# Half-by-half output products for all later units of the second expert layer, with a per-unit count of finished first halves

A Trainium2 kernel in raw Bass, reviewed for correctness before it was run.

## The reference

~~~python
import numpy as np
import jax
import jax.numpy as jnp
def _softmax(x, axis=-1):
    return jax.nn.softmax(x, axis=axis)
def _gelu(x):
    return jax.nn.gelu(x, approximate=True)
def _silu(x):
    return jax.nn.silu(x)
def _sigmoid(x):
    return jax.nn.sigmoid(x)
def _layernorm(x, axis=-1, eps=1e-05):
    m = jnp.mean(x, axis=axis, keepdims=True)
    v = jnp.var(x, axis=axis, keepdims=True)
    return (x - m) / jnp.sqrt(v + eps)
def _scatter_add(tgt, idx, src, axis=0):
    return tgt.at[idx].add(src)
def _segment_sum(src, seg, n):
    return jax.ops.segment_sum(src, seg, n)
kernel_name = 'mk_recurrent_d2_jaxref_r8_1112e0'
def setup_inputs(seed: int=0):
    np.random.seed(seed)
    _w = jnp.asarray
    def _L0_attn_setup():
        import jax, jax.numpy as jnp
        import numpy as np
        DIM = 128
        B, N = (8, 512)
        EPS = 1e-06
        key = jax.random.key(seed)
        k1, k2, k3, k4 = jax.random.split(key, 4)
        x = jax.random.normal(k1, (B, N, DIM), dtype=jnp.float32)
        s = 1.0 / np.sqrt(DIM)
        W_qkv = jax.random.uniform(k2, (3 * DIM, DIM), jnp.float32, -s, s)
        W_out = jax.random.uniform(k3, (DIM, DIM), jnp.float32, -s, s)
        b_out = jax.random.uniform(k4, (DIM,), jnp.float32, -s, s)
        return {'x': x, 'W_qkv': W_qkv, 'W_out': W_out, 'b_out': b_out}
    _L0_attn_in = _L0_attn_setup()
    def _L0_ffn_setup():
        import jax, jax.numpy as jnp
        import numpy as np
        NUM_EXPERTS = 8
        TOP_K = 2
        D_MODEL = 128
        EXPERT_CAP = 64
        B, S = (4, 256)
        key = jax.random.key(seed)
        ks = jax.random.split(key, 4)
        scale = 1.0 / np.sqrt(D_MODEL)
        x = jax.random.normal(ks[0], (B, S, D_MODEL), dtype=jnp.float32)
        gate_w = jax.random.normal(ks[1], (D_MODEL, NUM_EXPERTS), dtype=jnp.float32) * scale
        w1 = jax.random.normal(ks[2], (NUM_EXPERTS, D_MODEL, EXPERT_CAP), dtype=jnp.float32) * scale
        b1 = jnp.zeros((NUM_EXPERTS, EXPERT_CAP), dtype=jnp.float32)
        w2 = jax.random.normal(ks[3], (NUM_EXPERTS, EXPERT_CAP, D_MODEL), dtype=jnp.float32) * (1.0 / np.sqrt(EXPERT_CAP))
        b2 = jnp.zeros((NUM_EXPERTS, D_MODEL), dtype=jnp.float32)
        return {'x': x, 'gate_w': gate_w, 'w1': w1, 'b1': b1, 'w2': w2, 'b2': b2}
    _L0_ffn_in = _L0_ffn_setup()
    def _L1_attn_setup():
        import jax, jax.numpy as jnp
        import numpy as np
        B, S, D_IN, D_H = (8, 256, 128, 128)
        LR = 0.01
        key = jax.random.key(seed)
        ks = jax.random.split(key, 6)
        return {'in_seq': jax.random.normal(ks[0], (B, S, D_IN), jnp.float32), 'theta_K': jax.random.normal(ks[1], (D_H, D_IN), jnp.float32) * 0.02, 'theta_V': jax.random.normal(ks[2], (D_H, D_IN), jnp.float32) * 0.02, 'theta_Q': jax.random.normal(ks[3], (D_H, D_IN), jnp.float32) * 0.02, 'W0': jax.random.normal(ks[4], (D_H, D_H), jnp.float32) * 0.02, 'b0': jnp.zeros((D_H,), jnp.float32)}
    _L1_attn_in = _L1_attn_setup()
    def _L1_ffn_setup():
        import jax, jax.numpy as jnp
        import numpy as np
        B, S, D = (4, 256, 128)
        F = 512
        E = 8
        K = 2
        EPS = 1e-09
        key = jax.random.key(seed)
        ks = jax.random.split(key, 6)
        scale = 0.02
        return {'x': jax.random.normal(ks[0], (B, S, D), dtype=jnp.float32), 'Wg': jax.random.normal(ks[1], (D, E), dtype=jnp.float32) * scale, 'W1': jax.random.normal(ks[2], (E, D, F), dtype=jnp.float32) * scale, 'b1': jnp.zeros((E, F), dtype=jnp.float32), 'W2': jax.random.normal(ks[3], (E, F, D), dtype=jnp.float32) * scale, 'b2': jnp.zeros((E, D), dtype=jnp.float32)}
    _L1_ffn_in = _L1_ffn_setup()
    _d = {'L0_attn_x': _L0_attn_in['x'], 'L0_attn_W_qkv': _L0_attn_in['W_qkv'], 'L0_attn_W_out': _L0_attn_in['W_out'], 'L0_attn_b_out': _L0_attn_in['b_out'], 'L0_ffn_gate_w': _L0_ffn_in['gate_w'], 'L0_ffn_w1': _L0_ffn_in['w1'], 'L0_ffn_b1': _L0_ffn_in['b1'], 'L0_ffn_w2': _L0_ffn_in['w2'], 'L0_ffn_b2': _L0_ffn_in['b2'], 'L1_attn_theta_K': _L1_attn_in['theta_K'], 'L1_attn_theta_V': _L1_attn_in['theta_V'], 'L1_attn_theta_Q': _L1_attn_in['theta_Q'], 'L1_attn_W0': _L1_attn_in['W0'], 'L1_attn_b0': _L1_attn_in['b0'], 'L1_ffn_Wg': _L1_ffn_in['Wg'], 'L1_ffn_W1': _L1_ffn_in['W1'], 'L1_ffn_b1': _L1_ffn_in['b1'], 'L1_ffn_W2': _L1_ffn_in['W2'], 'L1_ffn_b2': _L1_ffn_in['b2']}
    _x0 = _d['L0_attn_x']
    _d['L0_attn_x'] = jax.random.normal(jax.random.fold_in(jax.random.key(seed), 1), (16, 256, 128), dtype=_x0.dtype)
    del _x0
    return _d
def reference(L0_attn_x, L0_attn_W_qkv, L0_attn_W_out, L0_attn_b_out, L0_ffn_gate_w, L0_ffn_w1, L0_ffn_b1, L0_ffn_w2, L0_ffn_b2, L1_attn_theta_K, L1_attn_theta_V, L1_attn_theta_Q, L1_attn_W0, L1_attn_b0, L1_ffn_Wg, L1_ffn_W1, L1_ffn_b1, L1_ffn_W2, L1_ffn_b2):
    def _L0_attn_ref(x, W_qkv, W_out, b_out):
        import jax, jax.numpy as jnp
        import numpy as np
        DIM = 128
        B, N = (8, 512)
        EPS = 1e-06
        qkv = jnp.einsum('bnd,ed->bne', x, W_qkv)
        q, k, v = jnp.split(qkv, 3, axis=-1)
        q = jax.nn.relu(q) + EPS
        k = jax.nn.relu(k) + EPS
        kv = jnp.einsum('bnd,bne->bde', k, v)
        z = 1.0 / (jnp.einsum('bnd,bd->bn', q, k.sum(axis=1)) + EPS)
        attn = jnp.einsum('bnd,bde,bn->bne', q, kv, z)
        return jnp.einsum('bne,fe->bnf', attn, W_out) + b_out
    def _L0_ffn_ref(x, gate_w, w1, b1, w2, b2):
        import jax, jax.numpy as jnp
        import numpy as np
        NUM_EXPERTS = 8
        TOP_K = 2
        D_MODEL = 128
        EXPERT_CAP = 64
        B, S = (4, 256)
        Bx, Sx, D = x.shape
        xt = x.reshape(-1, D)
        gates = jax.nn.softmax(xt @ gate_w, axis=-1)
        topk_g, topk_i = jax.lax.top_k(gates, TOP_K)
        tok_w = topk_g.sum(axis=-1)
        sel = (topk_i[:, :, None] == jnp.arange(NUM_EXPERTS)[None, None, :]).any(axis=1)
        h = jax.nn.gelu(jnp.einsum('nd,edh->enh', xt, w1) + b1[:, None, :], approximate=False)
        y = jnp.einsum('enh,ehd->end', h, w2) + b2[:, None, :]
        out = jnp.einsum('end,ne,n->nd', y, sel.astype(x.dtype), tok_w)
        return out.reshape(Bx, Sx, D)
    def _L1_attn_ref(in_seq, theta_K, theta_V, theta_Q, W0, b0):
        import jax, jax.numpy as jnp
        import numpy as np
        B, S, D_IN, D_H = (8, 256, 128, 128)
        LR = 0.01
        d_h = W0.shape[0]
        K = jnp.einsum('bsd,ed->bse', in_seq, theta_K)
        V = jnp.einsum('bsd,ed->bse', in_seq, theta_V)
        Q = jnp.einsum('bsd,ed->bse', in_seq, theta_Q)
        def step(carry, kvq):
            W, b = carry
            k, v, q = kvq
            pred = W @ k + b
            g = 2.0 / d_h * (pred - v)
            W = W - LR * jnp.outer(g, k)
            b = b - LR * g
            out = W @ q + b
            return ((W, b), out)
        def run_seq(k_s, v_s, q_s):
            _, ys = jax.lax.scan(step, (W0, b0), (k_s, v_s, q_s))
            return ys
        return jax.vmap(run_seq)(K, V, Q)
    def _L1_ffn_ref(x, Wg, W1, b1, W2, b2):
        import jax, jax.numpy as jnp
        import numpy as np
        B, S, D = (4, 256, 128)
        F = 512
        E = 8
        K = 2
        EPS = 1e-09
        logits = jnp.einsum('bsd,de->bse', x, Wg)
        P = jax.nn.softmax(logits, axis=-1)
        _, topk_idx = jax.lax.top_k(P, K)
        mask = jax.nn.one_hot(topk_idx, E, dtype=x.dtype).sum(-2)
        P_topk = P * mask
        P_norm = P_topk / (P_topk.sum(axis=-1, keepdims=True) + EPS)
        h = jax.nn.gelu(jnp.einsum('bsd,edf->ebsf', x, W1) + b1[:, None, None, :], approximate=False)
        y_e = jnp.einsum('ebsf,efd->ebsd', h, W2) + b2[:, None, None, :]
        y = jnp.einsum('ebsd,bse->bsd', y_e, P_norm)
        return y
    x = L0_attn_x
    xn = _layernorm(x, axis=-1)
    s = _L0_attn_ref(xn, L0_attn_W_qkv, L0_attn_W_out, L0_attn_b_out)
    g = _silu(_L0_ffn_ref(xn, L0_ffn_gate_w, L0_ffn_w1, L0_ffn_b1, L0_ffn_w2, L0_ffn_b2))
    x = x + s * g
    xn = _layernorm(x, axis=-1)
    s = _L1_attn_ref(xn, L1_attn_theta_K, L1_attn_theta_V, L1_attn_theta_Q, L1_attn_W0, L1_attn_b0)
    g = _silu(_L1_ffn_ref(xn, L1_ffn_Wg, L1_ffn_W1, L1_ffn_b1, L1_ffn_W2, L1_ffn_b2))
    x = x + s * g
    return x
_drawn_inputs = setup_inputs
def setup_inputs(seed=0):
    import zlib
    import numpy as np
    out = dict(_drawn_inputs(seed))
    spreads = {'L0_ffn_b1': (0.0, 0.8),
     'L0_ffn_b2': (0.0, 0.8),
     'L1_attn_b0': (0.0, 0.8),
     'L1_ffn_b1': (0.0, 0.8),
     'L1_ffn_b2': (0.0, 0.8)}
    factors = {'L0_attn_W_qkv': 8.0,
     'L0_attn_W_out': 8.0,
     'L0_attn_b_out': 3.683,
     'L0_ffn_gate_w': 3.938,
     'L0_ffn_w1': 3.876,
     'L0_ffn_w2': 3.561,
     'L1_attn_theta_K': 8.0,
     'L1_attn_theta_V': 8.0,
     'L1_attn_theta_Q': 8.0,
     'L1_attn_W0': 8.0,
     'L1_ffn_Wg': 8.0,
     'L1_ffn_W1': 8.0,
     'L1_ffn_W2': 8.0}
    for name, (base, spread) in spreads.items():
        noise = np.random.default_rng([zlib.crc32(name.encode()), seed]).standard_normal(out[name].shape)
        drawn = base * np.exp(spread * noise) if base else spread * noise
        out[name] = jnp.asarray(drawn.astype(out[name].dtype))
    for name, factor in factors.items():
        out[name] = (out[name] * factor).astype(out[name].dtype)
    return out
~~~

## The kernel before

This version passed the check below.

Parts that the change does not touch are left out, as marked.

~~~python
from contextlib import ExitStack
import concourse.bass as bass
from concourse import mybir
F32 = mybir.dt.float32
BF16 = mybir.dt.bfloat16
I32 = mybir.dt.int32
U32 = mybir.dt.uint32
ALU = mybir.AluOpType
ACT = mybir.ActivationFunctionType
AX = mybir.AxisListType
P = 128
LN_EPS = 1e-5
ATT_EPS = 1e-6
NORM_EPS = 1e-9
LR = 0.01
RSQRT_SEED = 0x5F3759DF
EXP_FLOOR = -87.0
HUGE = float(1 << 60)
TILES = 4
LEVELS = 7
BASE = 16
FIRST = BASE.bit_length() - 1
BLOCKS = P // BASE
DIAG = BASE * (BASE + 1)
TILE_ROOM = BLOCKS * BASE * (P + 1)
NEWTON = 3
HALVES = 2
UNIT = HALVES * P
RING = 4
ROW = P + 2
COL_ID, COL_W = P, P + 1
CHOICES = 2
ENDS = ((0, 1), (1, 2), (2, 4), (4, 6), (6, 7), (7, 8))
YBUFS = 4
SLOT = P // TILES
PARTS = 3
XBUFS = 5
HALF = P // 2
GATES_LAG = 2
FIRST_IDLE = 12
IDLE = 2
WIDE = (0, 1, 6, 7)
FIRST_X = 2
ROOTS_TO = {0: 1, 1: 3, 3: 8}
ORDER = (
# ... lines 46 to 94 left out
def two_block_kernel(nc, x, W_qkv, W_out, b_out, gate_w, w1_0, b1_0, w2_0, b2_0,
                     theta_K, theta_V, theta_Q, W0, b0, Wg, W1, b1, W2, b2, out):
    seqs, seq_len, D = x.shape
    E = gate_w.shape[1]
    HID0 = E * w1_0.shape[2]
    F = W1.shape[2]
# ... lines 101 to 104 left out
    JF = F // P
    HT = E * JF
    tokens = n_tiles * P
    REGION = tokens + UNIT
    MIN_UNITS = 3
    FIRST_UNITS = 1
    FIRST_ALL = FIRST_UNITS * E
    FILLINGS = 2 + RING
    GROUP_SENDS = 16 * CHOICES * TILES
    GW = TILES * P
    RATE = 2.0 * LR / D
    x_rows = x.rearrange("s (h p) d -> p (s h) d", p=P)
    out_rows = out.rearrange("s (h p) d -> p (s h) d", p=P)
    routed = nc.dram_tensor("routed", (E * REGION, ROW), F32, kind="Internal").ap()
    results = nc.dram_tensor("results", (CHOICES * tokens + (FILLINGS + YBUFS) * UNIT, D), F32, kind="Internal").ap()
    n_room = nc.dram_tensor("n_room", (TILES, TILE_ROOM), F32, kind="Internal").ap()
    inv_room = nc.dram_tensor("inv_room", (2, TILES, TILE_ROOM), F32, kind="Internal").ap()
    def whole_rows(room):
        return room[..., 0:P * P]
    def diagonal_blocks(room):
        return (room.rearrange("t (b x) -> (t b) x", b=BLOCKS)[:, 0:BASE * P]
                .rearrange("n (r c) -> n r c", c=P)[:, :, 0:BASE])
    ctx = ExitStack()
    with ctx:
        def sb(name, shape, dt=F32):
            return ctx.enter_context(nc.sbuf_tensor(name, shape, dt))
        def banks(name):
            return ctx.enter_context(nc.psum_tensor(name, [P, 2, 512], F32))
        def sem(name):
            return ctx.enter_context(nc.semaphore(name))
        x_all = sb("x_all", [P, n_tiles, D])
        w1_all = sb("w1_all", [P, E, F])
        w2_all = sb("w2_all", [P, HT, D])
        w1_l0 = sb("w1_l0", [P, E, HID0 // E])
        w2_l0 = sb("w2_l0", [P, J0, D])
# ... lines 140 to 188 left out
        GT = 2 * TILES
# ... lines 190 to 238 left out
        xuT = sb("xuT", [P, UNIT])
        h1T = sb("h1T", [P, JF, UNIT])
        yw = nat[:, 0:YBUFS * HALVES, :].rearrange("p (i a) d -> p i a d", i=YBUFS)
        yb = sb("yb", [P, HALVES, D])
# ... lines 243 to 246 left out
        def mix1(first, end):
            return w1_all[:, first:end, :].rearrange("p g (t d) -> p (g t) d", d=D)
        res_lower = [w1_all[:, g, :].rearrange("p (a d) -> p a d", d=D) for g in range(groups - 1)] + [nT[0][:, :, :]]
        res_higher = [w2_all[:, g * TILES:(g + 1) * TILES, :] for g in range(groups)]
        psA, psB, psC, psD = (banks(n) for n in ("psA", "psB", "psC", "psD"))
        def rank_bank(g):
            return (psC[:, 1, GW - (TILES + 1) * E:GW] if g == groups - 1 else psA[:, 1, P:P + (TILES + 1) * E])
        def sum_ps_of(g):
            return (psD, psA, psB, psC)[(g - 1) // 2][:, (g - 1) % 2, :]
        def tiles(ps, n=TILES):
            return ps.rearrange("p (t d) -> p t d", d=P)[:, 0:n, :]
        def pairs(ps):
            return ps[:, :, :].rearrange("p b (t d) -> p b t d", t=2)
        def by_pair(m):
            return m.rearrange("p (b t) d -> p b t d", b=2)
        x_in = [sem(f"x_in{i}") for i in range(3)]
        w_nat = sem("w_nat")
        w_small = sem("w_small")
        w_gates = sem("w_gates")
        w_b2 = sem("w_b2")
        w_l0 = sem("w_l0")
        w_l1 = sem("w_l1")
        consts = sem("consts")
        ident_in = sem("ident_in")
        b2_zeroed = sem("b2_zeroed")
        b2_ready = sem("b2_ready")
        pool_order = sem("pool_order")
        prep_ps = sem("prep_ps")
        prep_sb = sem("prep_sb")
        prep_dve = sem("prep_dve")
        dve_order = sem("dve_order")
        apart = sem("apart")
        table_ready = sem("table_ready")
        fill_in = sem("fill_in")
        prefilled = sem("prefilled")
        inv_zeroed = sem("inv_zeroed")
        n_out = sem("n_out")
        n_base_in = sem("n_base_in")
        inv_out = sem("inv_out")
        inv_in = sem("inv_in")
        half_ps = sem("half_ps")
        reach_ready = sem("reach_ready")
        sum_sb = sem("sum_sb")
        lower_in = [sem(f"lower_in{g}") for g in range(groups)]
        res_in = [sem(f"res_in{g}") for g in range(groups)]
        S = {n: sem(n) for n in (
            "roots0_ready", "roots1_ready", "xn0_ready", "xt0_ps", "xt0_ready", "v0_ps", "v0_ready", "lg0_read", "k0_ps", "k0_ready", "q0_ps",
            "q0_ready", "d_ready", "th_ready", "tanh_ready", "sel0_ready", "selb_ready", "tok_ready", "weights_ready",
            "kv0_ps", "kv0_ready", "selT_ps", "selT_ready", "att_ps", "z0_ready", "s0_raw", "s0_ready",
            "hid0_ps", "hg0_ready", "y0_ps", "gg0_ready", "silu0_ready", "x1_ready", "xn1_ready",
            "xt1_ps", "xt1_ready", "res_ps", "res_ready", "lg1_read", "rank_ps", "rank_read", "slots_ready",
            "copy_sent", "rows_sent", "rows_landed",
            "kT_ps", "kT_ready", "qT_ps", "qT_ready", "n_ps", "n_ready", "qk_ps", "qk_ready",
            "cross_ps", "cross_ready", "base_ready",
            *(f"xinv{lv}_ready" for lv in range(FIRST, LEVELS - 1)),
            *(f"xinvT{lv}_ready" for lv in range(FIRST, LEVELS)),
            *(f"join{lv}_ps" for lv in range(FIRST, LEVELS)),
            *(f"p{lv}_ps" for lv in range(FIRST, LEVELS)),
            *(f"p{lv}_ready" for lv in range(FIRST, LEVELS)),
            "xt_ps",
            "u1_ps", "u1_ready", "res2_ps", "res2_ready", "u2_ps", "u2_ready", "o_ps",
            "s1_ready",
            "unit_in",
            "ring_free",
            "xu_ready", "xuT_ps", "xuT_ready",
            "hid_ps",
            "gelu_ready",
            "h1_free",
            "yb_ready",
            "yw_ready",
            *(f"y_sent{i}" for i in range(YBUFS)),
            "y_landed",
            "sum_ps", "mix_ready", "silu1_ready", "x2_ready", "x_out",
        )}
        SEEDED = {"y_landed": YBUFS, "unit_in": 1, "ring_free": RING, "h1_free": JF,
                  "gelu_ready": JF, "yw_ready": HALVES}
        def wait_on(eng, name, value):
            eng.wait_ge(S[name], value + SEEDED.get(name, 0))
        def blocks(m, lv, odd):
            return m.rearrange("p t (n a b) -> p t n a b", a=2, b=1 << lv)[:, :, :, odd, :]
        def halves(ps, lv, odd, g):
            if g in WIDE:
                return blocks(tiles(ps), lv, odd)
            return packed(ps, lv)
        def packed(ps, lv):
            return ps[:, 0:TILES * HALF].rearrange("p (t n b) -> p t n b", t=TILES, b=1 << lv)
        assert J0 == 4 and BASE == 16 and LEVELS == 7 and E == 8
        def gate_tiles(p):
            first = 0 if p < groups else TILES
            return slice(first, GT if p >= GATES_LAG else TILES)
        def first_pass(eng, work, unit_work):
            for entry in ORDER:
                g, step = entry.split(" ", 1)
                if g == "U":
                    what, *k = step.split()
                    unit_work(what, *map(int, k))
                else:
                    work(step, int(g))
        def resid_banks(g):
            return psD if g < FIRST_X else psC if g == groups - 1 else psB
        MAX_UNITS = (CHOICES * tokens) // UNIT + MIN_UNITS * E
        def unit_bounds(eng, first=0, last=E + 1):
            eng.wait_ge(table_ready, 1)
            return [eng.value_load(table[0:1, e:e + 1], min_val=FIRST_ALL, max_val=MAX_UNITS)
                    for e in range(first, last)]
        def other_units(eng, bounds, hid, out, between=lambda: None):
            for e in range(E):
                hid(bounds[e], e)
# ... lines 355 to 358 left out
            between()
            out(bounds[E] - 1, E - 1, None)
        block = ctx.enter_context(nc.Block())
        @block.sync
        def _(sp):
# ... lines 364 to 399 left out
            def work(step, g):
# ... lines 401 to 408 left out
                elif step == "diag":
# ... lines 410 to 417 left out
                    elif g == 2:
                        sp.dma_start(w2_all[:, :, :], W2.rearrange("e f d -> (e f) d")
                                     .rearrange("(k p) d -> p k d", p=P)).then_inc(w_l1, 16)
                    elif g == 3:
# ... lines 422 to 470 left out
            def units_for(g, c):
                return sp.value_load(reach[0:1, 2 * g + c:2 * g + c + 1], min_val=FIRST_ALL, max_val=MAX_UNITS)
            sp.wait_ge(reach_ready, 1)
            for g in range(groups - 2):
# ... lines 475 to 497 left out
        def _(pool):
# ... lines 499 to 571 left out
            def work(step, g):
# ... lines 573 to 584 left out
                elif step.startswith("send"):
# ... lines 586 to 592 left out
                    for c in range(CHOICES):
                        pool.indirect_dma_start(
                            routed[:, :], bass.IndirectOffsetOnAxis(ap=slot[par][:, c, t:t + 1], axis=0),
                            send[par][:, c, t, :], None).then_inc(S["rows_sent"], 16)
            def send_results(u, buf):
                for a in range(HALVES):
                    wait_on(pool, "yw_ready", u * HALVES + a + 1)
                    pool.sem_inc(apart, 1)
                    pool.indirect_dma_start(
                        results[:, :], bass.IndirectOffsetOnAxis(ap=y_to[:, buf, a:a + 1], axis=0),
                        yw[:, buf, a, :], None).then_inc(S[f"y_sent{buf}"], 16)
                if not (isinstance(u, int) and u == 0):
                    pool.wait_ge(S[f"y_sent{(buf - 1) % YBUFS}"], (u - buf + (YBUFS if buf else 0)) * (16 * HALVES // YBUFS))
# ... lines 606 to 615 left out
            rounds_end = pool.value_load(table[0:1, 2 * E + 1:2 * E + 2], min_val=FIRST_ALL,
                                         max_val=MAX_UNITS + YBUFS - 1)
            assert FIRST_ALL % YBUFS == 0
            with pool.Fori(FIRST_ALL, rounds_end, YBUFS) as u:
                for buf in range(YBUFS):
                    send_results(u + buf if buf else u, buf)
# ... lines 622 to 630 left out
        def _(pe):
            mm = nc.tensor.matmul
            tr = nc.tensor.transpose
            def idle_products(n, to=psC[:, 1, 0:P]):
                for _ in range(n):
                    mm(to, ident[:, :], ident[:, :], start=True, stop=True)
# ... lines 637 to 645 left out
            tr(psD[:, 1, 3 * P:3 * P + HT + J0], b1_nat[:, :],
               ident[0:HT + J0, 0:HT + J0]).then_inc(prep_ps, 1)
            pe.sem_inc(S["h1_free"], SEEDED["h1_free"])
            def col(t):
                return slice(t * P, (t + 1) * P)
            def work(step, g):
                def ready(name, per=1, k=1):
# ... lines 653 to 660 left out
                elif step == "weights":
                    pe.wait_ge(prep_sb, 3)
                    mm(psC[:, 0, 0:P], nat[:, NAT_TQ, :], w0T, start=True, stop=True)
                    mm(psB[:, 1, 0:P], nat[:, NAT_TK, :], w0T, start=True, stop=True).then_inc(prep_ps, 1)
                elif step == "xt0":
# ... lines 666 to 779 left out
                elif step == "kT":
                    if g:
                        wait_on(pe, "cross_ready", g)
                    if g == groups - 1:
                        wait_on(pe, "res_ready", groups)
                        wait_on(pe, "lg1_read", groups)
                    mm(psC[:, 0, :], tkT, xT[:, :], start=True, stop=True).then_inc(S["kT_ps"], 1)
                elif step == "qT":
                    if g:
                        wait_on(pe, "qk_ready", g)
                    if g == groups - 1:
                        wait_on(pe, "rank_read", groups)
                    mm(psC[:, 1, :], tqT, xT[:, :], start=True, stop=True).then_inc(S["qT_ps"], 1)
                elif step == "gram_n":
                    ready("kT_ready")
                    for t in range(TILES):
                        last = mm(psC[:, 0, col(t)], kT[:, col(t)], kT[:, col(t)], start=True, stop=True)
                    last.then_inc(S["n_ps"], 1)
                elif step == "gram_q":
                    ready("kT_ready")
                    ready("qT_ready")
                    for t in range(TILES):
                        last = mm(psC[:, 1, col(t)], kT[:, col(t)], qT[:, col(t)], start=True, stop=True)
                    last.then_inc(S["qk_ps"], 1)
                elif step == "gram_x":
                    ready("n_ready")
                    for s in range(2):
                        a, b = col(2 * s), col(2 * s + 1)
                        mm(psC[:, 0, a], kT[:, a], kT[:, b], start=True, stop=True)
                        last = mm(psC[:, 0, b], kT[:, a], qT[:, b], start=True, stop=True)
                    last.then_inc(S["cross_ps"], 1)
                elif step == f"half{LEVELS - 1}":
# ... lines 812 to 878 left out
                    for s in range(2):
                        last = mm(psD[:, 0, col(s)], xinvT[par][:, 2 * s + 1, :], res2[:, s, :],
                                  start=True, stop=True)
                    last.then_inc(S["u2_ps"], 1)
                elif step == "out":
                    if g == 0:
                        pe.wait_ge(prep_sb, 4)
                    ready("qk_ready")
                    ready("u2_ready")
                    for t in range(TILES):
                        o = psD[:, 1, col(t)]
                        mm(o, xT[:, col(t)], m_out[:, :], start=True, stop=False)
                        if t % 2:
                            mm(o, crossT[par][:, t, :], upd[:, t - 1, :], start=False, stop=False)
                        last = mm(o, qkT[par][:, t, :], upd[:, t, :], start=False, stop=True)
                    last.then_inc(S["o_ps"], 1)
            def turn(u):
                pe.wait_ge(S["xu_ready"], u + 1)
                for a in range(HALVES):
                    last = tr(psB[:, 0, col(a)], xu[:, a, :], ident[:, :])
                last.then_inc(S["xuT_ps"], 1)
            def hid(u, e):
                pe.wait_ge(S["xuT_ready"], u + 1)
                for j in range(JF):
                    if j % 2 == 0:
                        wait_on(pe, "gelu_ready", (u - 1) * JF + j + 2)
                    last = mm(psA[:, j // 2, (j % 2) * UNIT:(j % 2 + 1) * UNIT],
                              w1_all[:, e, j * P:(j + 1) * P], xuT[:, :], start=True, stop=True)
                    if j % 2:
                        last.then_inc(S["hid_ps"], 1)
                turn(u + 1)
            def out(u, f, e):
                wait_on(pe, "yw_ready", u * HALVES)
                if e is None:
                    for a in range(HALVES):
                        for k in range(JF):
                            if a == 0:
                                wait_on(pe, "gelu_ready", u * JF + k + 1)
                            last = mm(psC[:, a, 0:D], h1T[:, k, a * P:(a + 1) * P],
                                      w2_all[:, f * JF + k, :], start=(k == 0), stop=(k == JF - 1))
                            if a == HALVES - 1:
                                last.then_inc(S["h1_free"], 1)
                        if a == 0:
                            last.then_inc(half_ps, 1)
                    return
                for k in range(JF):
                    wait_on(pe, "gelu_ready", u * JF + k + 1)
                    for a in range(HALVES):
                        last = mm(psC[:, a, 0:D], h1T[:, k, a * P:(a + 1) * P],
                                  w2_all[:, f * JF + k, :], start=(k == 0), stop=(k == JF - 1))
                    last.then_inc(S["h1_free"], 1)
            def first_out(u):
                wait_on(pe, "yw_ready", u * HALVES)
                for a in range(HALVES):
                    for k in range(JF):
                        if a == 0:
                            wait_on(pe, "gelu_ready", u * JF + k + 1)
                        last = mm(psB[:, 1, col(a)], h1T[:, k, a * P:(a + 1) * P],
                                  w2_all[:, u % E * JF + k, :], start=(k == 0), stop=(k == JF - 1))
                        if a == HALVES - 1:
                            last.then_inc(S["h1_free"], 1)
            def unit_work(what, k=0):
                if what == "first":
                    pe.wait_ge(w_l1, 16 * 3)
                    wait_on(pe, "s0_raw", groups)
                    wait_on(pe, "gg0_ready", groups)
                    wait_on(pe, "res_ready", groups - 1)
                    wait_on(pe, "lg1_read", groups - 1)
                    wait_on(pe, "rank_read", groups - 1)
                    turn(0)
                elif what == "hid":
                    load_bounds(BOUNDS_BY[k])
                    hid(k, k % E)
                elif what == "out":
                    first_out(k)
            bounds = []
            BOUNDS_BY = [min(max(2 * (k - 3), 0) + (k == FIRST_ALL - 1), E + 1) for k in range(FIRST_ALL)]
            def load_bounds(upto):
                if len(bounds) < upto:
                    bounds.extend(unit_bounds(pe, len(bounds), upto))
            first_pass(pe, work, unit_work)
            def lower(g):
                pe.wait_ge(lower_in[g], 16)
                if g == 1:
# ... lines 963 to 967 left out
                mm(sum_ps_of(g), ident[:, :], res_lower[g], start=True, stop=False)
            other_units(pe, bounds, hid, out, lambda: lower(1))
            for g in range(2, groups):
                lower(g)
# ... lines 972 to 975 left out
        def _(act):
            load_small(act)
            f = nc.scalar.activation
            act.sem_inc(S["gelu_ready"], SEEDED["gelu_ready"])
            def normalise(to, g, rstd, shift, first, signal):
                for t in range(TILES):
# ... lines 982 to 984 left out
            def work(step, g):
# ... lines 986 to 994 left out
                elif step == "weights":
                    f(wT[:, 4:7, :], tiles(psD[:, 1, :], 3), ACT.Copy)
                    f(b1T[:, :], psD[:, 1, 3 * P:3 * P + HT + J0], ACT.Copy).then_inc(prep_sb, 1)
                    act.wait_ge(prep_ps, 4)
                    f(m_out[:, :], psC[:, 0, 0:P], ACT.Copy).then_inc(prep_sb, 1)
                elif step == "cb0":
                    act.wait_ge(w_small, 16 * 2)
# ... lines 1002 to 1057 left out
                elif step == "kT":
                    ready("kT_ps")
                    f(kT[:, :], psC[:, 0, :], ACT.Copy).then_inc(S["kT_ready"], 1)
                elif step == "qT":
                    ready("qT_ps")
                    f(qT[:, :], psC[:, 1, :], ACT.Copy).then_inc(S["qT_ready"], 1)
                elif step == "gram_x":
                    ready("cross_ps")
                    f(crossT[par][:, 0::2, :], tiles(psC[:, 0, :])[:, 0::2, :], ACT.Copy,
                      scale=-RATE, bias=-RATE)
                    f(crossT[par][:, 1::2, :], tiles(psC[:, 0, :])[:, 1::2, :], ACT.Copy,
                      bias=1.0).then_inc(S["cross_ready"], 1)
                elif step == f"half{LEVELS - 1}":
# ... lines 1071 to 1100 left out
            def gelus(u, e):
                for j in range(JF):
                    n = e * JF + j
                    if j % 2 == 0:
                        act.wait_ge(S["hid_ps"], u * (JF // 2) + j // 2 + 1)
                    wait_on(act, "h1_free", (u - 1) * JF + j + 1)
                    f(h1T[:, j, :], psA[:, j // 2, (j % 2) * UNIT:(j % 2 + 1) * UNIT], ACT.Gelu,
                      bias=b1T[:, n:n + 1]).then_inc(S["gelu_ready"], 1)
            def out(u, f, e):
                if e is not None:
                    gelus(u + 1, e)
            def unit_work(what, k=0):
# ... lines 1113 to 1118 left out
                elif what == "out":
                    gelus(k + 1, (k + 1) % E)
                    if k > FIRST_ALL // 2 - 1:
                        bounds.extend(unit_bounds(act, len(bounds), len(bounds) + (E + 1) // 3))
            bounds = []
            first_pass(act, work, unit_work)
            other_units(act, bounds, lambda u, e: turned(u + 1), out)
            f(silu_first[:, :], b1T[:, 0:1], ACT.Silu)
            act.wait_ge(sum_sb, 1)
# ... lines 1128 to 1132 left out
        def _(dve):
# ... lines 1134 to 1143 left out
            def weight_products():
# ... lines 1145 to 1148 left out
                dve.wait_ge(prep_dve, 1)
                v.tensor_scalar(res_gate1[:, 0:D], res_gate1[:, 0:D], RATE, None, ALU.mult).then_inc(prep_dve, 1)
                dve.sem_inc(S["ring_free"], SEEDED["ring_free"])
                dve.sem_inc(S["yw_ready"], SEEDED["yw_ready"])
                v.tensor_copy(filled[:, :], region0[:, :]).then_inc(prep_dve, 1)
                dve.wait_ge(prep_dve, 3)
            def split_b2():
# ... lines 1156 to 1164 left out
                link(v.tensor_copy(b2_part[2][:, :], b2_rest[:, :]))
                link(v.tensor_scalar(b2_sum[:, :], b2_part[0][:, :], part_of[:, 0:1], None, ALU.mult))
                for k in (1, 2):
                    link(v.tensor_scalar(b2_rest[:, :], b2_part[k][:, :], part_of[:, k:k + 1], None, ALU.mult))
                    link(v.tensor_tensor(b2_sum[:, :], b2_sum[:, :], b2_rest[:, :], ALU.add))
                for t in range(TILES):
# ... lines 1171 to 1180 left out
            def inverse_roots(rstd, shift, mv, first, n, signal):
                ts = slice(first, first + n)
                r, a, ve, sd = rstd[:, ts], nt_a[:, 0:n], var_e[:, 0:n], seed[:, 0:n]
                link(v.tensor_scalar(ve, mv[:, ts, 1], LN_EPS, None, ALU.add))
                link(v.tensor_scalar(sd, ve.bitcast(I32), 1, None, ALU.logical_shift_right))
                link(v.tensor_scalar(r.bitcast(I32), sd, -1.0, float(RSQRT_SEED), ALU.mult, ALU.add))
                for _ in range(NEWTON):
# ... lines 1188 to 1198 left out
            def within(m, size, row, col, rows, cols):
                at = row * BASE + col
                return (m.rearrange("n (i x) -> n i x", x=size * (BASE + 1))[:, :, at:at + rows * BASE]
                        .rearrange("n i (r c) -> n i r c", c=BASE)[:, :, :, 0:cols])
            def base_inverse():
# ... lines 1204 to 1229 left out
            def work(step, g):
# ... lines 1231 to 1234 left out
                def four(m):
                    return m.unsqueeze(1).broadcast_to([P, TILES, P])
                def odd_mask(lv):
                    return blocks(four(mask_lv[:, lv - FIRST, :].bitcast(I32)), lv, 1)
                def gates_of(m):
                    return m[:, gate_tiles(g)]
                def each(m, n=E):
                    return m.unsqueeze(2).broadcast_to([P, m.shape[1], n])
                def twice(m):
                    return m.unsqueeze(1).broadcast_to([P, CHOICES, *m.shape[1:]])
                if step == "stats":
                    if g in (1, 3):
# ... lines 1247 to 1259 left out
                elif step == "floor":
# ... lines 1261 to 1264 left out
                    d = gates_of(d_lg)
                    v.tensor_scalar(d, d, EXP_FLOOR, None, ALU.max).then_inc(S["d_ready"], 1)
                elif step == "sel":
                    ready("d_ready")
# ... lines 1269 to 1324 left out
                elif step == "att":
                    ready("att_ps")
                    link(v.tensor_scalar(z0[:, :].rearrange("p (b t) -> p b t", b=2), pairs(psA)[:, :, :, D],
                                         ATT_EPS, None, ALU.add))
                    v.reciprocal(z0[:, :], z0[:, :]).then_inc(S["z0_ready"], 1)
                elif step == "bias0":
# ... lines 1331 to 1381 left out
                elif step == "gram_n":
                    if g == 0:
                        dve.wait_ge(consts, 3)
                    ready("n_ps")
                    v.scalar_tensor_tensor(nT[par][:, :, :], tiles(psC[:, 0, :]), 1.0, four(mask_n[:, :]),
                                           ALU.add, ALU.mult).then_inc(S["n_ready"], 1)
                elif step == "base":
# ... lines 1389 to 1393 left out
                elif step == "gram_q":
                    ready("qk_ps")
                    v.scalar_tensor_tensor(qkT[par][:, :, :], tiles(psC[:, 1, :]), 1.0, four(mask_q[:, :]),
                                           ALU.add, ALU.mult).then_inc(S["qk_ready"], 1)
                elif step.startswith("join") and int(step[4:]) < LEVELS - 1:
# ... lines 1399 to 1416 left out
            def make_table():
                link(v.tensor_tensor(cnt_f[:, :], filled[0:1, :], region0[0:1, :], ALU.subtract))
                link(v.tensor_scalar(cnt_i[:, :], cnt_f[:, :], float(UNIT - 1), None, ALU.add))
                link(v.tensor_scalar(units_i[:, :], cnt_i[:, :], UNIT.bit_length() - 1, None,
                                     ALU.logical_shift_right))
                link(v.tensor_scalar(cnt_f[:, :], units_i[:, :], float(MIN_UNITS), -float(FIRST_UNITS), ALU.max,
                                     ALU.add))
                link(v.memset(bound_f[:, 0:1], float(FIRST_ALL)))
                for e in range(E):
                    link(v.tensor_tensor(bound_f[:, e + 1:e + 2], bound_f[:, e:e + 1],
                                         cnt_f[:, e:e + 1], ALU.add))
                link(v.tensor_scalar(units_i[:, 0:1], bound_f[:, E:E + 1], float(YBUFS - 1), None, ALU.add))
                v.tensor_scalar(table[:, 2 * E + 1:2 * E + 2], units_i[:, 0:1], YBUFS.bit_length() - 1,
                                YBUFS.bit_length() - 1, ALU.logical_shift_right, ALU.logical_shift_left)
                v.tensor_copy(table[:, E + 1:2 * E + 1], filled[0:1, :])
                v.tensor_copy(table[:, 0:E + 1], bound_f[:, :]).then_inc(table_ready, 1)
                def per_group(m):
                    return m.unsqueeze(1).broadcast_to([1, groups - 1, 2])
                link(v.tensor_tensor(reach_f[:, :, :], held[:, :, :], per_group(region0[0:1, E - 2:E]), ALU.subtract))
                link(v.tensor_scalar(held_i[:, :, :], reach_f[:, :, :], float(UNIT - 1), None, ALU.add))
                link(v.tensor_scalar(held_i[:, :, :], held_i[:, :, :], UNIT.bit_length() - 1, None,
                                     ALU.logical_shift_right))
                link(v.tensor_scalar(reach_f[:, :, :], held_i[:, :, :], float(FIRST_UNITS), -float(FIRST_UNITS),
                                     ALU.max, ALU.add))
                v.tensor_tensor(reach[:, :].rearrange("a (p e) -> a p e", e=2), reach_f[:, :, :],
                                per_group(bound_f[:, E - 2:E]), ALU.add).then_inc(reach_ready, 1)
            def take(u):
                wait_on(dve, "unit_in", u * 16 + 16)
                v.tensor_scalar(xu[:, :, :],
                                ring[:, bass.ds(u % RING, 1), :, 0:D].rearrange("p r a d -> p (r a) d"),
                                1.0, None, ALU.mult).then_inc(S["xu_ready"], 1)
            def take_ahead(u):
                dve.wait_ge(S["xuT_ps"], u + 2)
                take(u + 2)
            def results_of(u, f, ps, by_halves=False):
                wait_on(dve, "yw_ready", u * HALVES)
                wait_on(dve, "y_landed", u - YBUFS + 1)
                at = ring[:, bass.ds(u % RING, 1), :, :]
                mine = bass.ds(u % YBUFS, 1)
                v.tensor_scalar(y_to[:, mine, :].rearrange("p r a -> p (r a)").unsqueeze(2),
                                at[:, :, :, COL_ID:COL_ID + 1].bitcast(I32)
                                .rearrange("p r a d -> p (r a) d"), 0.0, None, ALU.add)
                v.tensor_scalar(y_wt[:, :].unsqueeze(2), at[:, :, :, COL_W:COL_W + 1]
                                .rearrange("p r a d -> p (r a) d"), 1.0, None,
                                ALU.mult).then_inc(S["ring_free"], 1)
                wait_on(dve, "ring_free", u + 1)
                for a in range(HALVES):
                    last = v.tensor_scalar(yb[:, a, :], b2_all[:, f, :], y_wt[:, a:a + 1], None, ALU.mult)
                last.then_inc(S["yb_ready"], 1)
                wait_on(dve, "yb_ready", u + 1)
                for a in range(HALVES):
                    if a == 0 and by_halves:
                        dve.wait_ge(half_ps, 1)
                    else:
                        wait_on(dve, "h1_free", (u + 1) * JF)
                    v.scalar_tensor_tensor(yw[:, mine, a, :], ps[:, a:a + 1, :], y_wt[:, a:a + 1], yb[:, a:a + 1, :],
                                           ALU.mult, ALU.add).then_inc(S["yw_ready"], 1)
            def unit_work(what, k=0):
                if what == "first":
                    take(0)
                    dve.wait_ge(S["xuT_ps"], 1)
                    take(1)
                elif what == "hid":
                    take_ahead(k)
                elif what == "out":
                    results_of(k, k % E, tiles(psB[:, 1, :], HALVES))
                    if k > FIRST_ALL // 2 - 1:
                        bounds.extend(unit_bounds(dve, len(bounds), len(bounds) + (E + 1) // 3))
            bounds = []
            first_pass(dve, work, unit_work)
            other_units(dve, bounds, lambda u, e: take_ahead(u),
                        lambda u, f, e: results_of(u, f, psC[:, :, 0:D], e is None))
            def spare_places():
                wait_on(dve, "yw_ready", bounds[E] * HALVES)
                for n in range(YBUFS - 1):
                    wait_on(dve, "y_landed", bounds[E] + n - YBUFS + 1)
                    mine = bass.ds((bounds[E] + n) % YBUFS, 1)
                    v.tensor_scalar(y_to[:, mine, :].rearrange("p r a -> p (r a)").unsqueeze(2),
                                    spare[:, mine, :].rearrange("p r a -> p (r a)").unsqueeze(2), 0.0, None,
                                    ALU.add).then_inc(S["yw_ready"], HALVES)
            dve.wait_ge(lower_in[0], 16)
            dve.wait_ge(res_in[0], 16)
            v.tensor_tensor(mix1(0, 1), mix1(0, 1), res_higher[0], ALU.add).then_inc(sum_sb, 1)
            def finish(first, end):
                ts = slice(first * TILES, end * TILES)
                m = mix1(first, end)
                dve.wait_ge(S["silu1_ready"], end)
                v.tensor_tensor(m, s1[:, ts, :], m, ALU.mult).then_inc(S["mix_ready"], end - first)
                dve.wait_ge(S["mix_ready"], end)
                v.tensor_tensor(x_all[:, ts, :], x_all[:, ts, :], m, ALU.add).then_inc(S["x2_ready"], end - first)
            dve.wait_ge(S["s1_ready"], groups)
            for first, end in ENDS:
                finish(first, end)
                if first == 0:
                    spare_places()
_INS = ['L0_attn_x', 'L0_attn_W_qkv', 'L0_attn_W_out', 'L0_attn_b_out', 'L0_ffn_gate_w', 'L0_ffn_w1',
        'L0_ffn_b1', 'L0_ffn_w2', 'L0_ffn_b2', 'L1_attn_theta_K', 'L1_attn_theta_V',
        'L1_attn_theta_Q', 'L1_attn_W0', 'L1_attn_b0', 'L1_ffn_Wg', 'L1_ffn_W1', 'L1_ffn_b1',
        'L1_ffn_W2', 'L1_ffn_b2']
_OUTS = [((16, 256, 128), 'float32')]
def kernel(**inputs):
    import numpy as _np
    import concourse.bacc as _bacc
    from concourse import mybir as _mybir
    from concourse.bass_utils import run_bass_kernel_spmd as _run
    nc = _bacc.Bacc("TRN2", target_bir_lowering=False, num_devices=1)
    arrays, args = {}, []
    for name in _INS:
        a = _np.ascontiguousarray(inputs[name])
        arrays[f"in_{name}_dram"] = a
        args.append(nc.dram_tensor(f"in_{name}_dram", a.shape, _mybir.dt.from_np(a.dtype), kind="ExternalInput").ap())
    for i, (shape, dtype) in enumerate(_OUTS):
        dt = _mybir.dt.from_np(_np.dtype(dtype))
        args.append(nc.dram_tensor(f"out_{i}_dram", shape, dt, kind="ExternalOutput").ap())
    two_block_kernel(nc, *args)
    r = _run(nc, [arrays], core_ids=[0])
    got = tuple(r.results[0][f"out_{i}_dram"] for i in range(len(_OUTS)))
    return got[0]
~~~

## The change

Previously, of the units handled by `other_units`, only the very last computed its two token halves one after the other, so that the Vector engine could scale and bias the first half while TensorE worked on the second. The change gives every unit handled by `other_units` that order. `half_ps` becomes a running count that TensorE raises once per unit, after the first half's last product. The Vector engine waits for the count belonging to its unit before it reads the first half, and still waits on `h1_free` for the second half.

~~~diff
--- before.py
+++ after.py
@@ -283,9 +283,8 @@
         n_out = sem("n_out")
         n_base_in = sem("n_base_in")
         inv_out = sem("inv_out")
         inv_in = sem("inv_in")
-        half_ps = sem("half_ps")
         reach_ready = sem("reach_ready")
         sum_sb = sem("sum_sb")
         lower_in = [sem(f"lower_in{g}") for g in range(groups)]
         res_in = [sem(f"res_in{g}") for g in range(groups)]
@@ -315,8 +314,9 @@
             "yb_ready",
             "yw_ready",
             *(f"y_sent{i}" for i in range(YBUFS)),
             "y_landed",
+            "half_ps",
             "sum_ps", "mix_ready", "silu1_ready", "x2_ready", "x_out",
         )}
         SEEDED = {"y_landed": YBUFS, "unit_in": 1, "ring_free": RING, "h1_free": JF,
                   "gelu_ready": JF, "yw_ready": HALVES}
@@ -908,26 +908,18 @@
                         last.then_inc(S["hid_ps"], 1)
                 turn(u + 1)
             def out(u, f, e):
                 wait_on(pe, "yw_ready", u * HALVES)
-                if e is None:
-                    for a in range(HALVES):
-                        for k in range(JF):
-                            if a == 0:
-                                wait_on(pe, "gelu_ready", u * JF + k + 1)
-                            last = mm(psC[:, a, 0:D], h1T[:, k, a * P:(a + 1) * P],
-                                      w2_all[:, f * JF + k, :], start=(k == 0), stop=(k == JF - 1))
-                            if a == HALVES - 1:
-                                last.then_inc(S["h1_free"], 1)
+                for a in range(HALVES):
+                    for k in range(JF):
                         if a == 0:
-                            last.then_inc(half_ps, 1)
-                    return
-                for k in range(JF):
-                    wait_on(pe, "gelu_ready", u * JF + k + 1)
-                    for a in range(HALVES):
+                            wait_on(pe, "gelu_ready", u * JF + k + 1)
                         last = mm(psC[:, a, 0:D], h1T[:, k, a * P:(a + 1) * P],
                                   w2_all[:, f * JF + k, :], start=(k == 0), stop=(k == JF - 1))
-                    last.then_inc(S["h1_free"], 1)
+                        if a == HALVES - 1:
+                            last.then_inc(S["h1_free"], 1)
+                    if a == 0:
+                        last.then_inc(S["half_ps"], 1)
             def first_out(u):
                 wait_on(pe, "yw_ready", u * HALVES)
                 for a in range(HALVES):
                     for k in range(JF):
@@ -1465,9 +1457,9 @@
                 last.then_inc(S["yb_ready"], 1)
                 wait_on(dve, "yb_ready", u + 1)
                 for a in range(HALVES):
                     if a == 0 and by_halves:
-                        dve.wait_ge(half_ps, 1)
+                        dve.wait_ge(S["half_ps"], u + (1 - FIRST_ALL))
                     else:
                         wait_on(dve, "h1_free", (u + 1) * JF)
                     v.scalar_tensor_tensor(yw[:, mine, a, :], ps[:, a:a + 1, :], y_wt[:, a:a + 1], yb[:, a:a + 1, :],
                                            ALU.mult, ALU.add).then_inc(S["yw_ready"], 1)
@@ -1484,9 +1476,9 @@
                         bounds.extend(unit_bounds(dve, len(bounds), len(bounds) + (E + 1) // 3))
             bounds = []
             first_pass(dve, work, unit_work)
             other_units(dve, bounds, lambda u, e: take_ahead(u),
-                        lambda u, f, e: results_of(u, f, psC[:, :, 0:D], e is None))
+                        lambda u, f, e: results_of(u, f, psC[:, :, 0:D], True))
             def spare_places():
                 wait_on(dve, "yw_ready", bounds[E] * HALVES)
                 for n in range(YBUFS - 1):
                     wait_on(dve, "y_landed", bounds[E] + n - YBUFS + 1)
~~~

## The check

The check is the build for the chip, then a run in the instruction-level simulator with its race detector on. The run must end, and the outputs must be finite and agree with the reference within bounds. The ways it can end:

A. it passes
B. a data race: two accesses to the same memory (SBUF, PSUM or DRAM) that nothing orders, a PSUM bank conflict among them
C. a semaphore race: a wait that different increments can meet, or an increment or clear that is not ordered with a wait and can change what the wait sees
D. deadlock or hang: instructions wait on each other for ever, whether the build finds the cycle, the simulator stops, or the run times out
E. NaN or inf turns up in an output or on the way
F. wrong values: finite, but they differ from the reference by more than the check allows
G. a read of memory that was never written or still holds another tile's data, or an access out of bounds
H. the build refuses the kernel: no space, an operand or instruction that the hardware rules do not allow, or a check of the builder such as low-precision accumulation
I. the chip stops the program with an error

## The review, before the run

**PSUM banks of psC.** `psC` is `[P, 2, 512]` F32, so `psC[:, 0, 0:D]` and `psC[:, 1, 0:D]` are in different 2 KiB banks. The Vector engine reading half 0 while TensorE writes half 1 is legal. Each half's group runs from `start=(k == 0)` to `stop=(k == JF - 1)` in its own bank. The sum over k keeps its order, so the numerics do not change.

**Reuse of psC by the next unit.** `out` starts with `wait_on(pe, "yw_ready", u * HALVES)`. With the seed this means both halves of unit u-1 have been read. Safe.

**h1T and h1_free.** `h1_free` is raised at `a == HALVES - 1`, after both halves have used slice k. It rises JF = 4 times per unit, as before. ScalarE's `wait_on(act, "h1_free", (u - 1) * JF + j + 1)` therefore still protects the slice. The `gelu_ready` waits at a = 0 cover all four slices before a = 1 begins. Safe.

**Deadlock.** `out(u)` on TensorE needs the gelus of u and the yw of u-1. The gelus of u+1 need `h1_free` of u. Releasing slices later closes no cycle. The new wait asks for increments that need nothing from the Vector engine's later work, so it cannot hang.

**half_ps, the place that deserves the least trust.** Increments: one per call of TensorE's `out`, which only `other_units` uses. The first pass uses `first_out`, which does not touch the semaphore. Wait: `dve.wait_ge(S["half_ps"], u + (1 - FIRST_ALL))`, which is u - 7 with FIRST_ALL = 8. That is right only if the first unit sent through `out` is unit 8.

Which unit comes first has to be inferred, since four lines of `other_units` are not shown.
- In the first pass, ScalarE and the Vector engine load bounds under `if k > FIRST_ALL // 2 - 1`, `(E + 1) // 3` = 3 at a time. Steps k = 4, 5, 6 give exactly the 9 bounds needed.
- A step "out 7" would load three more, from `table[0:1, 9:12]`. Those hold `filled` positions, not unit bounds, and they would be loaded under `max_val=MAX_UNITS` (56).
- So the first pass appears to run hid 0..7 and out 0..6.
- The schedule is pipelined: ScalarE's `out(u, f, e)` runs `gelus(u + 1, e)`, and unit 8's hidden products come from `hid(bounds[0], 0)` in `other_units`. The natural next call is `out(bounds[e] - 1, ...)`, which is unit 7 for e = 0.

On that reading, `out` runs for units 7, 8, 9, and so on. After unit u's first half, `half_ps` is u - 6. The wait should be `u + (2 - FIRST_ALL)`.

Worked through:
- Unit 7: the wait is for 0, which passes at once.
- Unit 8: the wait is for 1, which unit 7 already supplied.
- Every later unit is met by its predecessor in the same way, so the wait orders nothing.

No other wait closes the gap. Before reading `ps[:, 0:1, :]` the Vector engine waits on `yw_ready`, `y_landed`, `ring_free` and `yb_ready`. None of these depends on TensorE's `out(u)`. `take_ahead` waits on `xuT_ps`, which is raised by `turn` inside `hid`, ahead of `out(u)` in TensorE's stream.

The `scalar_tensor_tensor` read of `psC[:, 0]` is then unordered against the matmuls writing the same bank. The Trainium skill's PSUM page says such same-bank overlap is not arbitrated and counts as a collision. The old code was sound: its first half waited on `h1_free` `(u + 1) * JF`, except in the last unit, where the sole increment was awaited as 1.

If the race went unreported, half 0 could use stale sums and the values could be wrong.

**Other points.** `half_ps` in `S` is unseeded and is waited on directly, which is consistent. Only TensorE raises it, in order, so no different increments can meet the wait. The smallest wait value is 0, so none is negative. Shapes, dtypes and allocations are unchanged.

Chances: A 14%, B 75%, C 2%, D 2%, E 1%, F 4%, G 1%, H 1%, I 0%.

Forecast: B

## The result

The version failed with a data race.

~~~text
PsumBankConflict: PSUM bank conflict (core 0): DVE READ(psC) and the earlier PE WRITE(psC) both use PSUM bank 4, partitions 0-31, and nothing orders them: the earlier instruction is PE instruction #1259 and engine DVE is only synchronized with PE instructions through #1255. Two engines may not access one 2048-byte PSUM bank within the same 32-partition quadrant at the same time, reads included and whether or not their bytes overlap (here partitions 0-127 on PE and 0-127 on DVE): the bank is one single-ported RAM per partition and the hardware does not arbitrate. On trn2 the NEFF runs to completion and NRT reports TRAINIUM_NC_ERROR_TYPE_PSUM_COLLISION (NRT_EXEC_COMPLETED_WITH_ERR, code 1004), a colliding read can return corrupted data and a colliding Activation or DVE write is mostly dropped; measured for every pairing of a PE write, an Activation read or write and a DVE read or write in one block, clean across quadrants and across banks. Order the two with a semaphore wait, or put them on different banks. (neuron-cc's scheduler fences such pairs, in a pass concourse does not run; Tile serializes the accesses to each PSUM bank.)
Prior Instruction I-3566 :  PE Matmult wait:S[gelu_ready]>=R[PE_tmp_3540] out=[dt.float32@psC_set:[[1024, 128], [1, 128]]] in=[dt.float32@w2_all_set+3968:[[4096, 128], [1, 128]], dt.float32@h1T_set+768:[[1024, 128], [1, 128]]] start_tensor_calc=False stop_tensor_calc=True tile_size=(128, 128) tile_position=(0, 0)  update:S[half_ps]++1
Current Instruction I-7720 : DVE TensorScalarPtr out=[dt.float32@nat_set:R[DVE_tmp_7718][[1024, 128], [1, 128]]] in=[dt.float32@psC_set:[[1024, 128], [1, 128]], dt.float32@y_wt_set:[[2, 128], [1, 1]], dt.float32@yb_set:[[256, 128], [1, 128]]] op0=AluOpType.mult reverse0=False op1=AluOpType.add reverse1=False apply_transpose=False is_tensor_scalar_addr=False is_scalar_tensor_tensor=True is_tensor_tensor_scan=False negate_second_output=False  update:S[yw_ready]++1
~~~

## The repair

A later version passed the same check. Against the failing version:

~~~diff
--- before.py
+++ after.py
@@ -312,19 +312,19 @@
             "gelu_ready",
             "h1_free",
             "yb_ready",
             "yw_ready",
             *(f"y_sent{i}" for i in range(YBUFS)),
             "y_landed",
             "half_ps",
             "sum_ps", "mix_ready", "silu1_ready", "x2_ready", "x_out",
         )}
-        SEEDED = {"y_landed": YBUFS, "unit_in": 1, "ring_free": RING, "h1_free": JF,
+        SEEDED = {"half_ps": FIRST_ALL - 1, "y_landed": YBUFS, "unit_in": 1, "ring_free": RING, "h1_free": JF,
                   "gelu_ready": JF, "yw_ready": HALVES}
         def wait_on(eng, name, value):
             eng.wait_ge(S[name], value + SEEDED.get(name, 0))
         def blocks(m, lv, odd):
             return m.rearrange("p t (n a b) -> p t n a b", a=2, b=1 << lv)[:, :, :, odd, :]
         def halves(ps, lv, odd, g):
             if g in WIDE:
                 return blocks(tiles(ps), lv, odd)
             return packed(ps, lv)
@@ -640,18 +640,19 @@
             pe.wait_ge(w_nat, 16 * (8 + 2))
             for n, i in enumerate((NAT_Q, NAT_K, NAT_OUT, NAT_TK)):
                 last = tr(psD[:, 0, n * P:(n + 1) * P], nat[:, i, :], ident[:, :])
             last.then_inc(prep_ps, 1)
             for n, i in enumerate((NAT_TQ, NAT_TV, NAT_W0)):
                 tr(psD[:, 1, n * P:(n + 1) * P], nat[:, i, :], ident[:, :])
             tr(psD[:, 1, 3 * P:3 * P + HT + J0], b1_nat[:, :],
                ident[0:HT + J0, 0:HT + J0]).then_inc(prep_ps, 1)
             pe.sem_inc(S["h1_free"], SEEDED["h1_free"])
+            pe.sem_inc(S["half_ps"], SEEDED["half_ps"])
             def col(t):
                 return slice(t * P, (t + 1) * P)
             def work(step, g):
                 def ready(name, per=1, k=1):
                     wait_on(pe, name, g * per + k)
                 ps_x = resid_banks(g)
                 par, xT0, xT = g % 2, xnT0[g % 2], xnT1[g % XBUFS]
                 if step == "idle":
                     idle_products(IDLE)
@@ -1452,19 +1453,19 @@
                                 .rearrange("p r a d -> p (r a) d"), 1.0, None,
                                 ALU.mult).then_inc(S["ring_free"], 1)
                 wait_on(dve, "ring_free", u + 1)
                 for a in range(HALVES):
                     last = v.tensor_scalar(yb[:, a, :], b2_all[:, f, :], y_wt[:, a:a + 1], None, ALU.mult)
                 last.then_inc(S["yb_ready"], 1)
                 wait_on(dve, "yb_ready", u + 1)
                 for a in range(HALVES):
                     if a == 0 and by_halves:
-                        dve.wait_ge(S["half_ps"], u + (1 - FIRST_ALL))
+                        wait_on(dve, "half_ps", u + 2 - FIRST_ALL)
                     else:
                         wait_on(dve, "h1_free", (u + 1) * JF)
                     v.scalar_tensor_tensor(yw[:, mine, a, :], ps[:, a:a + 1, :], y_wt[:, a:a + 1], yb[:, a:a + 1, :],
                                            ALU.mult, ALU.add).then_inc(S["yw_ready"], 1)
             def unit_work(what, k=0):
                 if what == "first":
                     take(0)
                     dve.wait_ge(S["xuT_ps"], 1)
                     take(1)
~~~

## Which parts matter

Each of these was run through the same check:

- only the part of the repair at lines 321 to 321 (from `SEEDED = {"y_landed": YBUFS, "unit_in": 1, "ring_free": RING, "h1_free`) of the failing version: failed with a data race, as before
- the repair without its part at lines 649 to 649 (from `def col(t):`) of the failing version: deadlocked ("DeadlockException: Deadlock detected! / simulate(): machine quiescent with 6 timeline(s) still parked — deadlock: /   core 0 I-1612: parked on SemWait { wait: SyncWait { sync_type: semaphore, id: 233, ant_name: Some("yw_ready"), wait_mode: sem_ge_imm, wait_value: Some(17), wait_reg: None }, receive_overhead_ns: 8 }")
- the repair without its part at lines 1461 to 1461 (from `dve.wait_ge(S["half_ps"], u + (1 - FIRST_ALL))`) of the failing version: failed with a data race, as before

## Why

**The fault.** The new wait `dve.wait_ge(S["half_ps"], u + (1 - FIRST_ALL))` asks for one unit too few. FIRST_ALL is `FIRST_UNITS * E` = 8, so the wait is for u - 7.

`half_ps` rises once per call of TensorE's `out`, at `last.then_inc(S["half_ps"], 1)`. The first pass uses `first_out`, which does not raise it. The first unit through `out` is unit 7, so after unit u's first half the count is u - 6. Unit 7 waits for 0, which is always met. Unit 8 waits for 1, which unit 7 has already supplied. Every later unit's wait is likewise met by the unit before it.

**That unit 7 comes first** rests on a run, although the calling lines are left out. The deadlocked run parks on `yw_ready` at 17. The seed is HALVES = 2, so the unseeded value is 15, which is `u * HALVES + a + 1` with u = 7 and a = 0: Pool's `send_results` for unit 7. Units up to 6 had finished, and unit 7's first half never arrived.

**The message.** psA, psB and psC take two banks each, so bank 4 is `psC[:, 0]`. The matmul updates `half_ps`, has `stop_tensor_calc=True`, and reads h1T at 768 = 3 * 256. It is therefore k = 3, a = 0, the last product of a first half. The Vector instruction is the `scalar_tensor_tensor` for a = 0.

The Vector engine was ordered only through #1255, four instructions before #1259. That fits the four products of the half (JF = 4) following the last transpose of `turn`, which `take_ahead` awaits through `xuT_ps`. The numbering itself is not printed, so this is an inference.

The w2_all offset is 3968 = 31 * 128, which means f = 7. That fits unit 7 but also the last expert's own units, so this offset alone does not settle the reported trip.

**The repair.** The cure is the threshold. `wait_on(dve, "half_ps", u + 2 - FIRST_ALL)` with a seed of 7 waits for u + 1. With the seed added, the count after unit u's first half is 7 + u - 6 = u + 1. The wait is now met only by unit u's own increment, so it truly orders the read.

The seed adds the same 7 to both sides. It is bookkeeping that must be consistent:
- The `SEEDED` entry alone left the race. Nothing in the failing version looks it up for `half_ps`: its wait calls `wait_ge` directly, and no `sem_inc` adds the seed.
- Without `pe.sem_inc(S["half_ps"], SEEDED["half_ps"])`, the Vector engine in `results_of` for unit 7 waits for 8, while TensorE's `out` for unit 7 brings the count only to 1. Pool's later step for unit 7 then waits for 17 on `yw_ready`. TensorE's next `out`, unit 8, needs `yw_ready` at 18, so nobody raises `half_ps` again. Only Pool's wait is printed; the others follow from the code.
- Without the changed wait, the race remains. The count starts at 7 while the wait is still u - 7, which is even weaker.

The arithmetic gives a smaller repair: `dve.wait_ge(S["half_ps"], u + (2 - FIRST_ALL))` with no seed at all (not run).

The reordered loops on TensorE and the move of `half_ps` into `S` are not at fault: the repair leaves both in place. Whether the failing version's values would have been wrong is not shown. The tool reports the write as the earlier access in that run.

## On a chip

Yes, when the timing lets the two overlap: the Trainium skill's PSUM page says that engines using the same bank and quadrant together are not arbitrated, that the run ends with status 1004, and that a colliding read mostly returns wrong data. By the code, the Vector engine could also read the half before its products are complete. This rests on that page, the tool message and the code; nothing was run on a chip.

## The review in hindsight

The forecast was right, and for the cause that the runs confirm. The deciding step was to count the increments of `half_ps` from the first unit that goes through `out`, rather than from FIRST_ALL. With the calls left out, it inferred unit 7 from the bound loads: steps k = 4, 5, 6 at three loads each give the 9 bounds, so an "out 7" in the first pass would load too many. The parked value 17 in the deadlocked run supports this.

It then checked that no other wait closes the gap, and named `xuT_ps` as raised ahead of `out(u)` in TensorE's stream. The tool's synchronisation point four instructions back agrees. Its corrected expression, `u + (2 - FIRST_ALL)`, is the one the repair uses apart from the seed. No real flaw stands out.

## What to carry to other kernels

When a one-shot semaphore becomes a running count, write down the count just after the producer serves its first index, and check that the consumer's wait for that index equals it. A wait that is one too low is met by the previous trip's increment, or on the first trip by the starting count, so it causes no hang and does not order the read after its own trip's write. If a seed is used, the table entry, the actual increment and the wait must change together: here one omission left the race and another deadlocked.
